# A change to a kernel

A Trainium2 kernel in raw Bass. Each change is traced through the code before it is run; then its result is given, and at the end why.

## The inputs

The reference program's inputs, by name, type and shape:

~~~text
x: float32 [6250, 256]
src: int32 [206250]
dst: int32 [206250]
edge_weight: float32 [206250]
L0_gnn_W: float32 [2, 256, 256]
L0_gnn_bias: float32 [256]
L0_ffn_gate_w: float32 [256, 16]
L0_ffn_gate_b: float32 [16]
L0_ffn_w1: float32 [16, 256, 512]
L0_ffn_b1: float32 [16, 512]
L0_ffn_w2: float32 [16, 512, 256]
L0_ffn_b2: float32 [16, 256]
L0_ffn_gamma: float32 [256]
L0_ffn_beta: float32 [256]
~~~

## The kernel

This version passes the check below. Parts that the changes do not touch are left out, as marked.

~~~python
from contextlib import ExitStack
import concourse.bass as bass
from concourse import mybir
ALU = mybir.AluOpType
ACT = mybir.ActivationFunctionType
AX_X = mybir.AxisListType.X
F32 = mybir.dt.float32
I32 = mybir.dt.int32
U32 = mybir.dt.uint32
P = 128
N = 6250
D = 256
DH = D // P
NE = 206250
EPS = 1e-5
W = -(-N // P)
LASTR = N - (W - 1) * P
NP = W * P
AS = 64
DUMMY = AS - 1
FIRST = 44
LC = 33
COLS = 1612
TWIN = 60
SUB = 17
FIRST_SUB = 6
CB = 3
EXT = FIRST + 2 * TWIN
LEAD = 4
ZAHEAD = 6
ZS = 6
ZEROS = 7 * P
assert COLS * P >= NE and SUB * TWIN <= 1024
def chunk_at(c):
    return 0 if c == 0 else FIRST + LC * (c - 1)
def chunk_cols(c):
    return FIRST if c == 0 else min(LC, COLS - chunk_at(c))
def subs_of(c):
    first = FIRST_SUB if c == 0 else 0
    starts = ([0] if first else []) + list(range(first, chunk_cols(c), SUB)) + [chunk_cols(c)]
    return [(j, k - j) for j, k in zip(starts, starts[1:])]
def subs_before(c):
    return sum(len(subs_of(k)) for k in range(c))
def puts_through(c, n):
    return sum(chunk_cols(k) for k in range(c % n, c + 1, n))
# ... lines 46 to 51 left out
PADS = END1 - REAL1
PAD_SRC = DUMMY * P
PAD_DST = NP - 1
CK = 125
CL = NE // CK
CHALO = TWIN + 1
FAR = 682.0
assert CK * CL == NE
LG = 7
LGS = W // LG
assert LG * LGS == W
PAIRS = -(-W // 2)
WIDE = 3
BLOCK_US = 0.434
POOL_US = 1.265
POOL_T0 = 38.0
LANDING = 12.2
ROWS_T0 = 177.0
FULL = 26
def windows_of(a):
    return [v for v in (2 * a, 2 * a + 1) if v < W]
def plan_columns():
    def ready(w):
        return POOL_T0 + POOL_US * (chunk_at(w + 1) if w + 1 < W else COLS) + LANDING
    free = ROWS_T0
    level = [2 * a for a in range(PAIRS)]
    after = []
    for w in range(W):
        free = max(free, ready(w)) + (W + w) * BLOCK_US
        jobs = []
        until = ready(w + 1) + (3.0 if w < FULL else 24.0) if w + 1 < W else 0.0
        pairs = [a for a in range(PAIRS) if 2 * a + 1 <= w]
        while pairs:
            a = min(pairs, key=lambda a: (level[a], a))
# ... lines 86 to 96 left out
COLUMNS, LEVEL = plan_columns()
SLOTS = 8
PIECE = 7
ORDER = [a for k in range(PAIRS // 2) for a in (PAIRS - 1 - k, k)] + [PAIRS // 2]
assert sorted(ORDER) == list(range(PAIRS)) and ORDER[0] == PAIRS - 1
W2_Y = 8
assert all(max(2 * a, n) >= 4 * W2_Y for a, n in enumerate(LEVEL))
X = 16
F = 512
FH = F // P
CAP = -(-N // P) * P + P
STEPS = (2 * N + X * (P - 1) + X) // P
SPARE = STEPS - -(-2 * N // P)
NSLOT = X * CAP + SPARE * P
ROW = D + 2
XR = 8
TG = 4
FILLS = X + SPARE
MROWS = 2 * NP + FILLS * P
assert STEPS <= P
FG = 6
SIZES = [2, 4, 6, 6, 6, 6, 6, 6, 4, 2]
FGS = [(sum(SIZES[:k]), n) for k, n in enumerate(SIZES)]
FGS.insert(2, (W - 1, 1))
assert sum(SIZES) == W - 1
ROUND = 8388608.0
def wait(eng, sem, value):
    if isinstance(value, int) and value <= 0:
        return
    eng.wait_ge(sem, value)
def wait_apart(eng, always, sem, value):
    if not isinstance(value, int):
        value = eng.to_reg(value)
    eng.wait_ge(always, 1)
    wait(eng, sem, value)
def tok_shape(i):
    v = windows_of(ORDER[i])
    return (LASTR if v[-1] == W - 1 else P), len(v)
def column_blocks(a, s0, s1):
    return [(v, range(max(s0, v), s1)) for v in windows_of(a)]
def last_blocks(a):
    return [(v, max(v, LEVEL[a])) for v in windows_of(a)]
def last_pieces(a):
    return [(v, s, min(W, s + PIECE)) for v, s0 in last_blocks(a) for s in range(s0, W, PIECE)]
def build(nc, x, src, dst, edge_weight, gnn_w, gnn_bias, gate_w, gate_b, w1, b1, w2, b2, gamma, beta, out):
    ctx = ExitStack()
    with ctx:
        def sb(name, shape, dt=F32):
            return ctx.enter_context(nc.sbuf_tensor(name, shape, dt))
        def bank(name):
            return ctx.enter_context(nc.psum_tensor(name, [P, 512], F32))
        def sem(name):
            return ctx.enter_context(nc.semaphore(name))
        def sems(name, n):
            return [sem(f"{name}{i}") for i in range(n)]
        def dram(name, shape, dt=F32):
            return nc.dram_tensor(name, shape, dt).ap()
# ... lines 154 to 156 left out
        ends1 = dram("ends1", (3, END1), I32)
        slot_in = dram("slot_in", (NSLOT, ROW))
        blank = dram("blank", (FILLS * P, ROW))
        moe_out = dram("moe_out", (MROWS, D))
        RING = SLOTS * PIECE * P
        room = sb("room", [P, RING + 2 * W * D])
        G = sb("G", [P, W, D])
        ring = [room[:, i * PIECE * P:(i + 1) * PIECE * P] for i in range(SLOTS)]
        YZ = room[:, RING:].rearrange("p (h w d) -> p h w d", h=2, w=W)
        W2_AT = RING + W * D - W2_Y * FH * D
        w2_sb = room[:, W2_AT:W2_AT + X * FH * D].rearrange("p (a d) -> p a d", d=D)
        TOK_AT = W2_AT + X * FH * D
        def yz(s):
            return YZ[:, :, W - 1 - s, :]
        def parts(base):
            used = [base]
            def part(n):
                used[0] += n
                return room[:, used[0] - n:used[0]]
            return part
# ... lines 177 to 205 left out
        FR = 4
# ... lines 207 to 215 left out
        def tokens_sb(name, n):
            return sb(name, [P, n, X])
        logits = tokens_sb("logits", 2)
        chosen = [tokens_sb(f"chosen{b}", 4) for b in range(2)]
        both = [tokens_sb(f"both{b}", 2) for b in range(2)]
# ... lines 221 to 228 left out
        step_cum = used[:, P + 3 * X:P + 4 * X]
        step_row = used[0:1, 2 * P:4 * P].bitcast(I32)
        fill_row = used[0:1, 4 * P + 2 * D:4 * P + 2 * D + X].bitcast(I32)
        gamma_sb = used[:, 4 * P:4 * P + D]
# ... lines 233 to 248 left out
        slow_i = sb("slow_i", [P, 1], I32)
        bias_sb = sb("bias_sb", [P, D])
        gate_w_sb = sb("gate_w_sb", [P, DH, X])
        gate_b_sb = sb("gate_b_sb", [P, X])
        b1_sb = sb("b1_sb", [P, X * FH])
        stats = sb("stats", [P, LG, 6])
        tok_mv = [sb(f"tok_mv{b}", [P, FG, 2]) for b in range(2)]
        tok_small = [sb(f"tok_small{b}", [P, 6, FG]) for b in range(2)]
        top_v = sb("top_v", [P, 2, 8])
        top_i = sb("top_i", [P, 2, 8], U32)
        top_f = sb("top_f", [P, 2, 2])
        gaps = sb("gaps", [P, 2 * PAIRS])
        pos_f = sb("pos_f", [P, 4])
        pos_t = [sb(f"pos_t{b}", [P, 4], I32) for b in range(2)]
        ids = sb("ids", [P, W, 2], I32)
        fill_ids = sb("fill_ids", [P, FILLS], I32)
        step_f = sb("step_f", [P, 4])
        done = sb("done", [P, 1])
        root_early = sb("root_early", [P, 1])
        s_src = sb("s_src", [P, 1], I32)
        s_dst = sb("s_dst", [P, 1], I32)
        s_w = sb("s_w", [P, 1])
        s_f = sb("s_f", [P, 5])
        s_at = sb("s_at", [P, 1], I32)
        s_val = sb("s_val", [P, 1])
        row_bank = [bank("row0"), bank("row1")]
        col_bank = [bank(f"col{i}") for i in range(CB)]
        mine_bank = bank("mine")
        eq = ctx.enter_context(nc.psum_tensor("eq", [P, 1024], F32))
        turn, small = eq[:, 0:512], eq[:, 512:1024]
        mix_bank = [[row_bank[0], row_bank[1], col_bank[0]], [col_bank[1], col_bank[2], mine_bank]]
        def mix_at(g, m, r):
            return mix_bank[g % 2][m // 2][0:r, (m % 2) * D:(m % 2 + 1) * D]
        def gate_at(i, r, m, n):
            return row_bank[0][0:r, (2 * (i % 2) + m) * X:(2 * (i % 2) + m + n) * X]
        iotas = sem("iotas")
        fills = sem("fills")
        consts_ready = sem("consts_ready")
        params_in = sem("params_in")
        gw_in = sem("gw_in")
        affine_in = sem("affine_in")
        ends_copied = sem("ends_copied")
        ends1_copied = sem("ends1_copied")
        dst_in = sem("dst_in")
        bad_ready = sem("bad_ready")
        bad_summed = sem("bad_summed")
        slow_known = sem("slow_known")
        x_in = sems("x_in", LGS)
        ln_var = sem("ln_var")
        ln_sd = sem("ln_sd")
        ln_scaled = sem("ln_scaled")
        ln_applied = sem("ln_applied")
        xn_turned = sem("xn_turned")
        xnT_kept = sem("xnT_kept")
        xn_projected = sem("xn_projected")
        yz_kept = sem("yz_kept")
        ext_in = sems("ext_in", 3)
        deduped = sem("deduped")
        zeroed = sems("zeroed", ZS)
        put = sems("put", 4)
        a_in = sems("a_in", SLOTS)
        a_used = sem("a_used")
        y_kept = sem("y_kept")
        row_kept = sem("row_kept")
        col_kept = sem("col_kept")
        slow_in = sems("slow_in", 5)
        slow_sel = sem("slow_sel")
        slow_summed = sem("slow_summed")
        slow_put = sem("slow_put")
# ... lines 318 to 324 left out
        tok_gated = sem("tok_gated")
        tok_chosen = sem("tok_chosen")
# ... lines 327 to 360 left out
        def as_row(a):
            return a.rearrange("(a n) -> a n", a=1)
        def as_column(a):
            return a.rearrange("(p a) -> p a", a=1)
        def rows_of(a, first, n):
            return a[first * P:(first + n) * P, :].rearrange("(w p) d -> p w d", p=P)
        def over(t, offset, dims):
            return bass.AP(t.tensor, t.offset + offset, [list(t.ap[0])] + dims)
        def edge_rows(a, c):
            return bass.AP(a.tensor, a.offset + chunk_at(c) * P - TWIN, [[chunk_cols(c), P], [1, chunk_cols(c) + 2 * TWIN]])
        def end_rows(a, c):
            width = a.shape[1]
            return bass.AP(a.tensor, a.offset, [[chunk_cols(c), P], [width, 3], [1, chunk_cols(c) + 2 * TWIN]])
        def load_ext(eng, c):
            e = ext[c % 3]
            n = chunk_cols(c) + 2 * TWIN
            wait(eng, deduped, subs_before(c - 2))
            if c in (0, W - 1):
                eng.dma_start(e[:, :, 0:n], end_rows(ends0 if c == 0 else ends1, c)).then_inc(ext_in[c % 3], 48)
            else:
                for k, a in enumerate((src, dst, edge_weight)):
                    view = edge_rows(a, c)
                    target = e[:, k, 0:n].bitcast(F32) if k == 2 else e[:, k, 0:n]
                    eng.dma_start(target, view).then_inc(ext_in[c % 3], 16)
        def fill_window(eng, w, run=224):
            wait(eng, zeroed[w % ZS], 16 * (w // ZS))
            eng.dma_start(adj_w[w, :, 0:W * P].rearrange("p (a b) -> p a b", b=run),
                          over(zeros[:, :], 0, [[0, W * P // run], [1, run]])).then_inc(zeroed[w % ZS], 16)
        def blank_spare(eng):
            eng.dma_start(slot_in[X * CAP:NSLOT, :], blank[X * P:FILLS * P, :]).then_inc(spare_blank, 16)
        def blank_tail(eng, e):
            at = eng.value_load(fill_row[0:1, e:e + 1], min_val=e * CAP, max_val=e * CAP + CAP - P)
            eng.dma_start(slot_in[bass.ds(at, P), :], blank[e * P:(e + 1) * P, :]).then_inc(tails_blank[e // TG], 16)
        def piece_of(v, s0, s1):
            return adj_w[v, :, s0 * P:s1 * P]
        def expert_of(eng, s):
            return eng.value_load(step_row[0:1, P + s:P + s + 1], min_val=0, max_val=X - 1)
        def load_w1(eng, s, e):
            eng.dma_start(w1_r[s % 4], w1[bass.ds(e, 1)].rearrange("e (k p) f -> p (e k) f", p=P)).then_inc(w1_in[s % 4], 16)
        def ring_count():
            used = [0]
            def take():
                used[0] += 1
                return used[0] - 1
            return take
        @block.sync
        def _(sp):
            for k, a in enumerate((src, dst, edge_weight)):
                target = ends0[k:k + 1, TWIN:END0]
                sp.dma_start(target.bitcast(F32) if k == 2 else target, as_row(a[0:REAL0])).then_inc(ends_copied, 16)
            pad3 = pad_i[:, :].rearrange("a (k n) -> a k n", k=3)
            sp.wait_ge(fills, 1)
# ... lines 413 to 424 left out
            for k, a in enumerate((src, dst, edge_weight)):
                target = ends1[k:k + 1, 0:REAL1]
                sp.dma_start(target.bitcast(F32) if k == 2 else target, as_row(a[END1_E:NE])).then_inc(ends1_copied, 16)
            sp.dma_start(ends1[:, REAL1:END1].rearrange("(a k) n -> a k n", a=1), pad3[:, :, 0:PADS]).then_inc(ends1_copied, 16)
            sp.wait_ge(fills, 2)
# ... lines 430 to 437 left out
            sp.wait_ge(slow_known, 1)
            slow = sp.value_load(slow_i[0:1, 0:1], min_val=0, max_val=1)
            with sp.If(slow):
                sp.wait_ge(ends1_copied, 64)
                def load_tile(k, parts3):
                    for n, (target, a) in enumerate(((s_src, parts3[0]), (s_dst, parts3[1]), (s_w, parts3[2]))):
                        sp.dma_start(target[:], as_column(a)).then_inc(slow_in[n], 16)
                    for n in range(2):
                        sp.dma_start(s_rowi[n], as_row(parts3[n]).partition_broadcast(P)).then_inc(slow_in[3 + n], 16)
# ... lines 447 to 450 left out
                    load_tile(k, [a[bass.ds(k * P, P)] for a in (src, dst, edge_weight)])
                sp.wait_ge(slow_stored, 16 * (NE // P))
                at = NE // P * P - END1_E
                rest = [ends1[k, at:at + P] for k in range(3)]
                load_tile(NE // P, [rest[0], rest[1], rest[2].bitcast(F32)])
            sp.wait_ge(yz_kept, W)
            sp.wait_ge(ends1_copied, 64)
            take = ring_count()
            def next_slot():
                i = take()
                wait(sp, a_used, i - SLOTS + 1)
                return ring[i % SLOTS], a_in[i % SLOTS]
            for w in range(W):
                sp.wait_ge(put[w % 4], 16 * puts_through(w, 4))
                for s in range(0, W, PIECE):
                    slot, arrived = next_slot()
                    sp.dma_start(slot, piece_of(w, s, s + PIECE)).then_inc(arrived, 16)
                for a, s0, s1 in COLUMNS[w]:
                    slot, arrived = next_slot()
                    sp.dma_start(slot[:, 0:2 * (s1 - s0) * P].rearrange("p (n k) -> p n k", n=2),
                                 adj_w[2 * a:2 * a + 2, :, s0 * P:s1 * P].rearrange("n p k -> p n k")).then_inc(arrived, 16)
            for i, a in enumerate(ORDER):
                for v, s0, s1 in last_pieces(a):
                    slot, arrived = next_slot()
                    sp.dma_start(slot[:, 0:(s1 - s0) * P], piece_of(v, s0, s1)).then_inc(arrived, 16)
                if i == 1:
                    sp.wait_ge(a_used, W * (W // PIECE) + sum(len(jobs) for jobs in COLUMNS))
                    for target, row in ((gamma_sb, gamma), (beta_sb, beta)):
                        sp.dma_start(target, as_row(row).partition_broadcast(P)).then_inc(affine_in, 16)
                if 1 <= i <= X // 2:
                    e = 2 * (i - 1)
                    sp.dma_start(w2_sb[:, e * FH:(e + 2) * FH, :], w2[e:e + 2].rearrange("e (k p) d -> p (e k) d", p=P)).then_inc(w2_in, 16)
            sp.wait_ge(a_used, take())
            sp.wait_ge(tails_known, 1)
            for e in (0, 1, 4, 5, 8, 9):
                blank_tail(sp, e)
            sp.wait_ge(steps_ready, 1)
            sp.wait_ge(spare_blank, 16)
            for b in range(3):
                sp.wait_ge(tok_scattered[b], 16 * sum(2 * tok_shape(i)[1] for i in range(b, PAIRS, 3)))
            for s in range(STEPS):
                if s % TG == 0 and s < X:
                    sp.wait_ge(tails_blank[s // TG], 16 * TG)
                if s == 3:
                    for e in (12, 13):
                        blank_tail(sp, e)
                at = sp.value_load(step_row[0:1, s:s + 1], min_val=0, max_val=NSLOT - P)
                e = expert_of(sp, s)
                x8 = s % XR
                wait(sp, y_out[s % 4], 16 * ((s - XR) // 4 + 1))
                sp.dma_start(xs[x8], slot_in[bass.ds(at, P), :]).then_inc(xs_in[x8], 16)
                sp.dma_start(b2_r[x8], b2[bass.ds(e, 1), :].partition_broadcast(P)).then_inc(b2_in[x8], 16)
                if s >= 4:
                    sp.wait_ge(up_done, s - 3)
                    load_w1(sp, s, e)
            for u in range(4):
                sp.wait_ge(y_out[u], 16 * len(range(u, STEPS, 4)))
            for g, (i, n) in enumerate(FGS):
                u = g % FR
                wait(sp, mixed, g - FR + 1)
                for k, y in enumerate((y_a, y_b)):
                    r = LASTR if i == W - 1 else P
                    by_row = moe_out[k * NP:(k + 1) * NP, :].rearrange("(p w) d -> p w d", w=W)
                    sp.dma_start(y[u][0:r, 0:n, :], by_row[0:r, i:i + n, :]).then_inc(m_in[u], 16)
            for u in range(FR):
                sp.wait_ge(stored[u], 16 * len(range(u, len(FGS), FR)))
        @block.gpsimd
        def _(pool):
            exact = True
            pool.iota(diff_id, [[-1, P]], base=0, channel_multiplier=1, allow_small_or_imprecise_dtypes=exact).then_inc(iotas, 1)
            pool.iota(need[:], [[P, W - 1]], base=P, channel_multiplier=0, allow_small_or_imprecise_dtypes=exact).then_inc(iotas, 1)
            pool.iota(spare_at[:], [[64, 2], [1, FIRST]], base=DUMMY * P, channel_multiplier=AS * P, allow_small_or_imprecise_dtypes=exact).then_inc(iotas, 1)
            pool.iota(col_id[:], [[1, X]], base=0, channel_multiplier=0, allow_small_or_imprecise_dtypes=exact).then_inc(iotas, 1)
            pool.iota(row_id[:], [[0, 1]], base=0, channel_multiplier=1, allow_small_or_imprecise_dtypes=exact).then_inc(iotas, 1)
            pool.iota(slot_base[:], [[CAP, X]], base=0, channel_multiplier=0, allow_small_or_imprecise_dtypes=exact).then_inc(iotas, 1)
            pool.iota(ids[:], [[1, W], [NP, 2]], base=0, channel_multiplier=W, allow_small_or_imprecise_dtypes=exact).then_inc(iotas, 1)
            pool.iota(fill_ids[:], [[P, FILLS]], base=2 * NP, channel_multiplier=1, allow_small_or_imprecise_dtypes=exact).then_inc(iotas, 1)
            pool.wait_ge(slow_known, 1)
            slow = pool.value_load(slow_i[0:1, 0:1], min_val=0, max_val=1)
            with pool.If(slow):
                for w in range(W - ZS, W):
                    pool.wait_ge(zeroed[w % ZS], 16 * (w // ZS + 1))
                with pool.Fori(0, NE // P + 1) as k:
                    wait_apart(pool, consts_ready, slow_put, k + 1)
                    pool.indirect_dma_start(adj[:, :], bass.IndirectOffsetOnAxis(ap=s_at[:, 0:1], axis=0),
                                            s_val[:, 0:1], None, compute_op=ALU.add).then_inc(slow_stored, 16)
                    wait_apart(pool, consts_ready, slow_stored, 16 * k + 16)
# ... lines 538 to 541 left out
            with pool.Else():
                for c in range(W):
                    for w in range(2) if c == 0 else range(c + 1, min(W, c + 2)):
                        pool.wait_ge(zeroed[w % ZS], 16 * (w // ZS + 1))
                    if c >= 2:
                        pool.wait_ge(put[(c - 2) % 4], 16 * puts_through(c - 2, 4))
                    sub_at = {j: n for n, (j, m) in enumerate(subs_of(c))}
                    for j in range(chunk_cols(c)):
# ... lines 550 to 552 left out
                        pool.indirect_dma_start(adj[:, :], bass.IndirectOffsetOnAxis(ap=idx_all[:, col:col + 1], axis=0),
                                                tot_all[:, col:col + 1], None).then_inc(put[c % 4], 16)
            for i in range(PAIRS):
                b = i % 3
                pool.wait_ge(tok_placed, i + 1)
                pool.wait_ge(tok_copied, i + 1)
                for n, v in enumerate(windows_of(ORDER[i])):
                    r = LASTR if v == W - 1 else P
                    for k in range(2):
                        pool.indirect_dma_start(slot_in[:, :], bass.IndirectOffsetOnAxis(ap=pos_t[i % 2][0:r, 2 * n + k:2 * n + k + 1], axis=0),
# ... lines 563 to 569 left out
        def _(act):
# ... lines 571 to 581 left out
            for g in range(LGS):
                last = g == LGS - 1
                n = LG - 1 if last else LG
                act.dma_start(G[:, g * LG:g * LG + n, :], rows_of(x, g * LG, n)).then_inc(x_in[g], 16)
                if last:
                    act.dma_start(G[0:LASTR, W - 1, :], x[(W - 1) * P:N, :]).then_inc(x_in[g], 16)
            def ln_root(g):
                act.wait_ge(ln_var, g + 1)
                act.activation(ln_small[:, 1, g * LG:(g + 1) * LG], ln_small[:, 0, g * LG:(g + 1) * LG], ACT.Sqrt).then_inc(ln_sd, 1)
            def apply(w):
                act.wait_ge(ln_scaled, w // LG + 1)
                wait(act, xn_turned, w - 1)
                act.activation(xn[w % 2], G[:, w, :], ACT.Identity, scale=ln_small[:, 4, w:w + 1],
                               bias=ln_small[:, 5, w:w + 1]).then_inc(ln_applied, 1)
            def keep_turned(w):
                act.wait_ge(xn_turned, w + 1)
                wait(act, xn_projected, w - 1)
                act.copy(xnT[w % 2], col_bank[w % 2][:, 0:D].rearrange("p (k t) -> p k t", t=P)).then_inc(xnT_kept, 1)
            def keep_projected(w):
                act.wait_ge(xn_projected, w + 1)
                act.copy(yz(w), row_bank[w % 2][:, :].rearrange("p (h d) -> p h d", h=2)).then_inc(yz_kept, 1)
            ln_root(0)
            apply(0)
# ... lines 605 to 617 left out
            act.wait_ge(slow_known, 1)
            slow = act.value_load(slow_i[0:1, 0:1], min_val=0, max_val=1)
            with act.If(slow):
                for w in range(ZAHEAD, W):
# ... lines 622 to 628 left out
            with act.Else():
                for c in range(LEAD + 1, W):
                    if c == W - 1:
                        act.wait_ge(ends1_copied, 64)
                    load_ext(act, c)
                    if c + 1 < W:
                        fill_window(act, c + 1)
                    if c == LEAD + 8:
                        act.wait_ge(blank_out, 48)
                        blank_spare(act)
            def tok_root(i):
                r, n = tok_shape(i)
                act.wait_ge(tok_var, i + 1)
                act.activation(tok_small[i % 2][0:r, 1, 0:n], tok_small[i % 2][0:r, 0, 0:n], ACT.Sqrt).then_inc(tok_sd, 1)
            def tok_norm(i):
                r, n = tok_shape(i)
                act.wait_ge(tok_scaled, i + 1)
                wait(act, tok_scattered[i % 3], 16 * sum(2 * tok_shape(k)[1] for k in range(i % 3, i, 3)))
                for k, signal in enumerate((tok_t, tok_copied)):
                    for m in range(n):
                        last = act.activation(tt[i % 3][0:r, m, k, 0:D], G[0:r, 2 * ORDER[i] + m, :], ACT.Identity,
                                              scale=tok_small[i % 2][0:r, 4, m:m + 1], bias=tok_small[i % 2][0:r, 5, m:m + 1])
                    last.then_inc(signal, 1)
            def tok_raise(i):
                r, n = tok_shape(i)
                act.wait_ge(tok_chosen, i + 1)
                act.activation(gaps[0:r, 2 * i:2 * i + n], gaps[0:r, 2 * i:2 * i + n], ACT.Exp).then_inc(tok_raised, 1)
            def tok_keep_turned(i):
                r, n = tok_shape(i)
                act.wait_ge(t_turned, i + 1)
                wait(act, tok_gated, i - 1)
                act.copy(tT[i % 2][:, 0:2 * n, 0:r], turn[:, :].rearrange("p (k t) -> p k t", t=P)[:, 0:2 * n, 0:r]).then_inc(tT_kept, 1)
            act.wait_ge(row_kept, W)
            for i in range(PAIRS + 2):
                if i >= 2:
                    tok_raise(i - 2)
                if i < PAIRS:
                    act.activation(root_early[:], ones[:, 0:1], ACT.Sqrt)
                if 1 <= i <= PAIRS:
                    tok_keep_turned(i - 1)
                if i < PAIRS:
                    tok_root(i)
                    tok_norm(i)
            def keep_xs(s):
                act.wait_ge(xs_turned, s + 1)
                wait(act, up_done, s - 1)
                act.copy(xsT[s % 2], turn[:, 0:D].rearrange("p (k t) -> p k t", t=P)).then_inc(xs_kept, 1)
            def keep_h(s):
                e = expert_of(act, s)
                act.wait_ge(up_done, s + 1)
                wait(act, down_done, s - 1)
                for c in range(FH):
                    last = act.activation(hT[s % 2][:, c, :], row_bank[s % 2][:, c * P:(c + 1) * P], ACT.Relu,
                                          bias=b1_sb[:, bass.ds(e * FH + c, 1)])
                last.then_inc(h_kept, 1)
            act.wait_ge(tails_known, 1)
            for e in (2, 3, 6, 7):
                blank_tail(act, e)
            act.wait_ge(steps_ready, 1)
            for s in range(2):
                load_w1(act, s, expert_of(act, s))
            for e in (10, 11):
                blank_tail(act, e)
            keep_xs(0)
            act.wait_ge(xs_in[1], 16)
            for s in range(2, 4):
                load_w1(act, s, expert_of(act, s))
            keep_h(0)
            keep_xs(1)
            for e in (14, 15):
                blank_tail(act, e)
            for s in range(STEPS):
                if s + 1 < STEPS:
                    keep_h(s + 1)
                if s + 2 < STEPS:
                    keep_xs(s + 2)
            for g, (i, n) in enumerate(FGS):
                r = LASTR if i == W - 1 else P
                act.wait_ge(var_known, g + 1)
                act.activation(tok_small[g % 2][0:r, 1, 0:n], tok_small[g % 2][0:r, 0, 0:n], ACT.Sqrt).then_inc(sd_known, 1)
                act.wait_ge(out_ready, g + 1)
                if i == W - 1:
                    act.dma_start(out[i * P:N, :], o_t[g % FR][0:r, 0, :]).then_inc(stored[g % FR], 16)
                else:
                    act.dma_start(rows_of(out, i, n), o_t[g % FR][:, 0:n, :]).then_inc(stored[g % FR], 16)
        @block.vector
        def _(dve):
            pad3 = pad_i[:, :].rearrange("a (k n) -> a k n", k=3)
            for k, value in enumerate((PAD_SRC, PAD_DST, 0)):
                dve.memset(pad3[:, k, :], value)
            dve.memset(dst_all[96:CK, CL:CL + CHALO], PAD_DST)
            dve.drain()
            dve.memset(done[:], 0.0).then_inc(fills, 1)
            dve.memset(zeros[:], 0.0).then_inc(fills, 1)
            dve.memset(G[:, W - 1, :], 0.0).then_inc(fills, 1)
            dve.memset(ones[:], 1.0)
            dve.memset(bad[:], 0.0)
            dve.wait_ge(iotas, 8)
            dve.tensor_scalar(ident[:], diff_id, 0.0, None, ALU.is_equal)
            dve.tensor_scalar(tri_eye[:, X:2 * X], diff_id[0:X, 0:X], 0.0, None, ALU.is_equal)
            dve.tensor_scalar(tri_eye[:, 0:X], diff_id[0:X, 0:X], 0.0, None, ALU.is_le)
            dve.tensor_scalar(below[:], diff_id, 0.0, None, ALU.is_lt)
            dve.drain()
            dve.memset(done[:], 0.0).then_inc(consts_ready, 1)
            dve.wait_ge(dst_in, 48)
            dve.tensor_tensor(dst_gap[0:CK, :], dst_all[0:CK, 1:CL + 1], dst_all[0:CK, 0:CL], ALU.subtract)
            dve.tensor_tensor(dst_far[0:CK, :], dst_all[0:CK, CHALO:CL + CHALO], dst_all[0:CK, 0:CL], ALU.subtract)
            dve.tensor_tensor(base_rowf[:, 0, :], base_row[:, :], need[:, :], ALU.subtract)
            dve.drain()
            dve.tensor_scalar(base_rowf[:, 1, :], base_rowf[:, 0, :], 0.0, None, ALU.is_lt)
            dve.tensor_reduce(bad[0:CK, 0:1], dst_gap[0:CK, :], AX_X, ALU.min)
# ... lines 740 to 751 left out
            dve.tensor_scalar(slow_i[:], small[:, 0:1], 0.0, None, ALU.is_gt).then_inc(slow_known, 1)
            def make_index(at, s, d, t0, t1, t2):
                dve.tensor_scalar(t0, s, P - 1, 13, ALU.bitwise_and, ALU.logical_shift_left)
                dve.tensor_scalar(t1, d, P - 1, None, ALU.bitwise_and)
                dve.tensor_scalar(t2, d, 7, 20, ALU.logical_shift_right, ALU.logical_shift_left)
                dve.tensor_scalar(at, s, 7, 7, ALU.logical_shift_right, ALU.logical_shift_left)
                dve.drain()
                dve.tensor_tensor(t0, t0, t1, ALU.bitwise_or)
                dve.tensor_tensor(t2, t2, at, ALU.bitwise_or)
                dve.drain()
                return dve.tensor_tensor(at, t0, t2, ALU.bitwise_or)
            def dedupe(c):
                e, n = ext[c % 3], chunk_cols(c)
# ... lines 765 to 791 left out
            def refine(small_, r, c0, c1):
                v, sd, a, t, s, z = (small_[0:r, k, c0:c1] for k in range(6))
                dve.drain()
                dve.tensor_tensor(t, a, a, ALU.mult)
                dve.drain()
                dve.tensor_tensor(t, t, v, ALU.mult)
                dve.drain()
                dve.tensor_scalar(t, t, -0.5, 1.5, ALU.mult, ALU.add)
                dve.drain()
                return dve.tensor_tensor(s, a, t, ALU.mult)
            def shift(small_, mv, r, c0, c1):
                dve.drain()
                return dve.scalar_tensor_tensor(out=small_[0:r, 5, c0:c1], in0=mv[0:r, c0:c1, 0], scalar=-1.0, in1=small_[0:r, 4, c0:c1],
                                                op0=ALU.mult, op1=ALU.mult)
            def ln_measure(g):
                dve.drain()
                dve.wait_ge(x_in[g], 32 if g == LGS - 1 else 16)
                for k in range(LG):
                    dve.bn_stats(stats[:, k, :], G[:, g * LG + k, :])
                dve.drain()
                for k in range(LG):
                    dve.bn_aggr(ln_mv[:, g * LG + k, :], stats[:, k, :])
                dve.drain()
                cols = slice(g * LG, (g + 1) * LG)
                dve.tensor_scalar(ln_small[:, 0, cols], ln_mv[:, cols, 1], EPS, None, ALU.add).then_inc(ln_var, 1)
            def ln_scale(g):
                dve.wait_ge(ln_sd, g + 1)
                dve.reciprocal(ln_small[:, 2, g * LG:(g + 1) * LG], ln_small[:, 1, g * LG:(g + 1) * LG])
                refine(ln_small, P, g * LG, (g + 1) * LG)
                shift(ln_small, ln_mv, P, g * LG, (g + 1) * LG).then_inc(ln_scaled, 1)
# ... lines 822 to 838 left out
            dedupe(3)
            slow = dve.value_load(slow_i[0:1, 0:1], min_val=0, max_val=1)
            with dve.If(slow):
                with dve.Fori(0, NE // P + 1) as k:
# ... lines 843 to 866 left out
            def add_bias(g, row):
                if row is beta_sb:
                    dve.wait_ge(affine_in, 32)
                dve.drain()
                g_all = G[:, g * LG:(g + 1) * LG, :]
                dve.tensor_tensor(g_all, g_all, over(row[:, :], 0, [[0, LG], [1, D]]), ALU.add)
            summed = [0]
            def pieces(n):
                summed[0] += n
                return summed[0]
            def keep_row(w):
                dve.drain()
                dve.wait_ge(a_used, pieces(W // PIECE))
                dve.tensor_tensor(yz(w)[:, 0, :], row_bank[w % 2][:, D:2 * D], yz(w)[:, 0, :], ALU.add).then_inc(y_kept, 1)
                if w > 0:
                    dve.tensor_tensor(G[:, w, :], row_bank[w % 2][:, 0:D], G[:, w, :], ALU.add).then_inc(row_kept, 1)
                else:
                    dve.engine_nop().then_inc(row_kept, 1)
            def keep_column(q, a, n, count):
                dve.drain()
                dve.wait_ge(a_used, pieces(count))
                g_pair = G[:, 2 * a:2 * a + n, :]
                return dve.tensor_tensor(g_pair, col_bank[q % CB][:, 0:n * D].rearrange("p (n d) -> p n d", d=D), g_pair, ALU.add).then_inc(col_kept, 1)
# ... lines 890 to 917 left out
            def tok_choose(i):
# ... lines 919 to 946 left out
                last.then_inc(tok_chosen, 1)
            def tok_place(i):
                r, n = tok_shape(i)
                rows = tt[i % 3][0:r, 0:n, :, :]
                dve.drain()
                dve.wait_ge(tok_raised, i + 1)
                dve.tensor_scalar(den[0:r, 0:n], gaps[0:r, 2 * i:2 * i + n], 1.0, None, ALU.add)
                dve.wait_ge(tok_copied, i + 1)
                dve.tensor_copy(rows[:, :, :, D].bitcast(I32), ids[0:r, 2 * ORDER[i]:2 * ORDER[i] + n, :])
                dve.wait_ge(tok_ranked, i + 1)
                dve.tensor_tensor(place[0:r, 0:n, :], small[0:r, 64:64 + n * X].rearrange("p (n e) -> p n e", e=X),
                                  over(slot_base[0:r, :], 0, [[0, n], [1, X]]), ALU.add)
                dve.drain()
                dve.reciprocal(rows[:, :, 0, D + 1], den[0:r, 0:n])
                dve.tensor_tensor(placed[0:r, 0:2 * n, :].rearrange("p (n k) e -> p n k e", k=2),
                                  chosen[i % 2][0:r, 0:2 * n, :].rearrange("p (n k) e -> p n k e", k=2),
                                  over(place[0:r, :, :], 0, [[X, n], [0, 2], [1, X]]), ALU.mult)
                dve.drain()
                dve.tensor_tensor(rows[:, :, 1, D + 1], gaps[0:r, 2 * i:2 * i + n], rows[:, :, 0, D + 1], ALU.mult)
                dve.tensor_reduce(pos_f[0:r, 0:2 * n], placed[0:r, 0:2 * n, :], AX_X, ALU.add)
                dve.drain()
                if i >= 2:
                    dve.wait_ge(tok_scattered[(i - 2) % 3], 16 * sum(2 * tok_shape(k)[1] for k in range((i - 2) % 3, i - 1, 3)))
                dve.tensor_copy(pos_t[i % 2][0:r, 0:2 * n], pos_f[0:r, 0:2 * n]).then_inc(tok_placed, 1)
            dve.memset(routed[0][:, :, :], 0.0)
            for i in range(PAIRS + 1):
                if i < PAIRS:
                    tok_measure(i, q + i)
                if i >= 2:
                    tok_place(i - 2)
                if i >= 1:
                    tok_choose(i - 1)
            dve.drain()
            dve.memset(done[:], 0.0).then_inc(counted, 1)
            def tiles_of(target, counts):
                dve.tensor_scalar(target, counts, 1.0 / P, (P - 1.0) / P - 0.498, ALU.mult, ALU.add)
                dve.drain()
                dve.tensor_scalar(target, target, ROUND, None, ALU.add)
                dve.drain()
                return dve.tensor_scalar(target, target, -ROUND, 1.0, ALU.add, ALU.max)
            dve.wait_ge(counted, 2)
            dve.tensor_tensor(fill_row, row_bank[1][0:1, 3 * P:3 * P + X], slot_base[0:1, :], ALU.add)
            dve.drain()
            dve.memset(done[:], 0.0).then_inc(tails_known, 1)
            tiles_of(tiles_T[:, :], row_bank[1][0:X, 0:P]).then_inc(tiles_ready, 1)
            tok_place(PAIRS - 1)
            dve.wait_ge(cumulated, 1)
            dve.tensor_copy(tiles_C, row_bank[1][:, 2 * P:2 * P + 2 * X])
            dve.drain()
            dve.tensor_scalar(step_cmp, tiles_C[:, 0:X], row_id[:], None, ALU.is_le)
            dve.drain()
            dve.tensor_tensor(step_cum, step_cmp, tiles_C[:, X:2 * X], ALU.mult)
            dve.tensor_reduce(step_f[:, 0:1], step_cmp, AX_X, ALU.add)
            dve.drain()
            dve.tensor_reduce(step_f[:, 1:2], step_cum, AX_X, ALU.add)
            dve.drain()
            dve.tensor_tensor(step_f[:, 2:3], row_id[:], step_f[:, 1:2], ALU.subtract)
            dve.tensor_scalar(step_f[:, 3:4], step_f[:, 0:1], float(CAP), None, ALU.mult)
            dve.drain()
            dve.scalar_tensor_tensor(out=step_f[:, 3:4], in0=step_f[:, 2:3], scalar=float(P), in1=step_f[:, 3:4], op0=ALU.mult, op1=ALU.add)
            dve.tensor_scalar(step_f[:, 0:1], step_f[:, 0:1], X - 1.0, None, ALU.min)
            dve.drain()
            dve.memset(done[:], 0.0).then_inc(steps_found, 1)
            dve.wait_ge(steps_turned, 1)
            dve.tensor_copy(step_row[:, :], small[0:1, 0:2 * P])
            dve.drain()
            dve.memset(done[:], 0.0).then_inc(steps_ready, 1)
            for s in range(STEPS):
                u, x8 = s % 4, xs[s % XR]
                dve.wait_ge(xs_in[s % XR], 16 * (s // XR + 1))
                dve.wait_ge(b2_in[s % XR], 16 * (s // XR + 1))
                dve.tensor_tensor(xb[s % 2], x8[:, 0:D], b2_r[s % XR], ALU.add)
                dve.drain()
                dve.tensor_scalar(xb[s % 2], xb[s % 2], x8[:, D + 1:D + 2], None, ALU.mult)
                dve.drain()
                wait(dve, y_out[u], 16 * (s // 4))
                dve.wait_ge(down_done, s + 1)
                dve.scalar_tensor_tensor(out=ys[u], in0=col_bank[s % 2][:, 0:D], scalar=x8[:, D + 1:D + 2], in1=xb[s % 2],
                                         op0=ALU.mult, op1=ALU.add).then_inc(ys_kept, 1)
                if s % 8 == 7 and s // 8 < LGS:
                    add_bias(s // 8, beta_sb)
            for g, (i, n) in enumerate(FGS):
                u, r = g % FR, (LASTR if i == W - 1 else P)
                small_, mv = tok_small[g % 2], tok_mv[g % 2]
                v, a, t, sc = (small_[0:r, k, 0:n] for k in (0, 2, 3, 4))
# ... lines 1032 to 1040 left out
                def invert():
                    dve.wait_ge(sd_known, g + 1)
                    dve.reciprocal(a, small_[0:r, 1, 0:n])
# ... lines 1044 to 1063 left out
        def _(pe):
# ... lines 1065 to 1067 left out
            def turn_xn(w):
                pe.wait_ge(ln_applied, w + 1)
                wait(pe, xnT_kept, w - 1)
                for k in range(DH):
                    last = pe.transpose(col_bank[w % 2][:, k * P:(k + 1) * P], xn[w % 2][:, k * P:(k + 1) * P], ident[:])
                last.then_inc(xn_turned, 1)
            def project(w):
                pe.wait_ge(xnT_kept, w + 1)
                wait(pe, yz_kept, w - 1)
                for k in range(DH):
                    last = pe.matmul(row_bank[w % 2][:, :], xnT[w % 2][:, k, :], gw[:, k, :, :].rearrange("p h d -> p (h d)"),
                                     start=(k == 0), stop=(k == DH - 1))
                last.then_inc(xn_projected, 1)
# ... lines 1081 to 1086 left out
            pe.wait_ge(slow_known, 1)
            slow = pe.value_load(slow_i[0:1, 0:1], min_val=0, max_val=1)
            with pe.If(slow):
                with pe.Fori(0, NE // P + 1) as k:
# ... lines 1091 to 1096 left out
            def next_slot():
                i = take()
                pe.wait_ge(a_in[i % SLOTS], 16 * (i // SLOTS + 1))
                return ring[i % SLOTS]
            def sum_row(w):
                wait(pe, row_kept, w - 1)
                for s0 in range(0, W, PIECE):
                    slot = next_slot()
                    for s in range(s0, s0 + PIECE):
                        block_ = slot[:, (s - s0) * P:(s - s0 + 1) * P]
                        if s < w:
                            wait(pe, y_kept, s + 1)
                            last = pe.matmul(row_bank[w % 2][:, :].rearrange("p (h d) -> p h d", h=2), block_, yz(s),
                                             start=(s == 0), stop=(s == W - 1))
                        else:
                            last = pe.matmul(row_bank[w % 2][:, D:2 * D], block_, yz(s)[:, 1, :], start=(s == 0), stop=(s == W - 1))
                    last.then_inc(a_used, 1)
            def sum_column(q, a, s0, s1):
                slot = next_slot()
                wait(pe, col_kept, q - CB + 1)
                pe.wait_ge(y_kept, s1)
                for n, (v, blocks) in enumerate(column_blocks(a, s0, s1)):
                    for s in blocks:
                        at = (n * (s1 - s0) + s - s0) * P
                        last = pe.matmul(col_bank[q % CB][:, n * D:(n + 1) * D], slot[:, at:at + P], yz(s)[:, 0, :],
                                         start=(s == blocks[0]), stop=(s == blocks[-1]))
                last.then_inc(a_used, 1)
# ... lines 1124 to 1143 left out
            def turn_t(i):
                r, n = tok_shape(i)
                pe.wait_ge(tok_t, i + 1)
                wait(pe, tT_kept, i)
                for m in range(n):
                    for k in range(DH):
                        last = pe.transpose(turn[:, (m * DH + k) * P:(m * DH + k) * P + r], tt[i % 3][0:r, m, 0, k * P:(k + 1) * P], ident[0:r, 0:r])
                last.then_inc(t_turned, 1)
            def gate(i):
                r, n = tok_shape(i)
                pe.wait_ge(tT_kept, i + 1)
                wait(pe, tok_chosen, i - 1)
                for m in range(n):
                    for k in range(DH):
                        last = pe.matmul(gate_at(i, r, m, 1), tT[i % 2][:, m * DH + k, 0:r], gate_w_sb[:, k, :],
                                         start=(k == 0), stop=(k == DH - 1))
                last.then_inc(tok_gated, 1)
            def rank(i):
                r, n = tok_shape(i)
                pe.wait_ge(tok_chosen, i + 1)
                wait(pe, tok_placed, i)
                target = small[0:r, 64:64 + n * X]
                pe.matmul(target, below[0:r, 0:r], both[i % 2][0:r, 0:n, :].rearrange("p n e -> p (n e)"), start=True, stop=False)
                pe.matmul(target, ones[:, 0:r], routed[i % 2][:, 0:n, :].rearrange("p n e -> p (n e)"), start=False, stop=True).then_inc(tok_ranked, 1)
            pe.wait_ge(params_in, 64)
            for i in range(PAIRS + 2):
                if i < PAIRS:
                    sum_last(q + i, ORDER[i], i - 2)
                elif i == PAIRS:
                    gate(i - 2)
                if 1 <= i <= PAIRS:
                    turn_t(i - 1)
                if i == PAIRS:
                    gate(i - 1)
                if 2 <= i <= PAIRS:
                    rank(i - 2)
            pe.wait_ge(counted, 1)
            pe.matmul(row_bank[1][0:1, 3 * P:3 * P + X], ones[:, 0:1], routed[PAIRS % 2][:, 0, :], start=True, stop=True)
            pe.matmul(row_bank[1][0:X, 0:P], routed[PAIRS % 2][:, 0, :], ones[:], start=True, stop=True).then_inc(counted, 1)
            rank(PAIRS - 1)
            pe.wait_ge(tiles_ready, 1)
            pe.matmul(row_bank[1][:, 2 * P:2 * P + 2 * X], tiles_T[:, :], tri_eye[:, :], start=True, stop=True).then_inc(cumulated, 1)
            pe.wait_ge(steps_found, 1)
            pe.wait_ge(tok_placed, PAIRS)
            pe.transpose(small[0:1, 0:P], step_f[:, 3:4], ident[:])
            pe.transpose(small[0:1, P:2 * P], step_f[:, 0:1], ident[:]).then_inc(steps_turned, 1)
            def turn_xs(s):
                pe.wait_ge(xs_in[s % XR], 16 * (s // XR + 1))
                wait(pe, xs_kept, s)
                for k in range(DH):
                    last = pe.transpose(turn[:, k * P:(k + 1) * P], xs[s % XR][:, k * P:(k + 1) * P], ident[:])
                last.then_inc(xs_turned, 1)
            def up(s):
                wait(pe, h_kept, s - 1)
                pe.wait_ge(xs_kept, s + 1)
                pe.wait_ge(w1_in[s % 4], 16 * (s // 4 + 1))
                for c in range(FH):
                    for k in range(DH):
                        last = pe.matmul(row_bank[s % 2][:, c * P:(c + 1) * P], w1_r[s % 4][:, k, c * P:(c + 1) * P], xsT[s % 2][:, k, :],
                                         start=(k == 0), stop=(k == DH - 1))
                last.then_inc(up_done, 1)
            def down(s):
                e = expert_of(pe, s)
                wait(pe, ys_kept, s - 1)
                pe.wait_ge(h_kept, s + 1)
                for c in range(FH):
                    last = pe.matmul(col_bank[s % 2][:, 0:D], hT[s % 2][:, c, :], w2_sb[:, bass.ds(e * FH + c, 1), :],
                                     start=(c == 0), stop=(c == FH - 1))
                last.then_inc(down_done, 1)
            pe.wait_ge(steps_ready, 1)
            pe.wait_ge(w2_in, 64)
            turn_xs(0)
            up(0)
            turn_xs(1)
# ... lines 1218 to 1223 left out
            for g, (i, n) in enumerate(FGS):
                u, r = g % FR, (LASTR if i == W - 1 else P)
                pe.wait_ge(m_in[u], 32 * (g // FR + 1))
                wait(pe, mix_used, g - 1)
# ... lines 1228 to 1231 left out
_INS = ["x", "src", "dst", "edge_weight", "L0_gnn_W", "L0_gnn_bias", "L0_ffn_gate_w", "L0_ffn_gate_b", "L0_ffn_w1",
        "L0_ffn_b1", "L0_ffn_w2", "L0_ffn_b2", "L0_ffn_gamma", "L0_ffn_beta"]
def kernel(**inputs):
# ... lines 1235 to 1239 left out
    for name in _INS:
        a = np.ascontiguousarray(inputs[name])
        arrays[f"in_{name}"] = a
        args.append(nc.dram_tensor(f"in_{name}", a.shape, mybir.dt.from_np(a.dtype), kind="ExternalInput").ap())
    args.append(nc.dram_tensor("out", (N, D), F32, kind="ExternalOutput").ap())
# ... lines 1245 to 1248 left out
~~~

## The check

Each version is built for the chip and then run in the instruction-level simulator with its race detector on. The run must end, and the outputs must be finite and agree with the reference within bounds. A version can fail by a data race, a semaphore race, a deadlock, NaN or inf, wrong values, a read of memory that it has not written, or a refusal by the build. The simulator fills memory that was never written with NaN and refuses most reads of bytes that still belong to an earlier tile.

## Change 1, to the kernel above

~~~diff
--- before.py
+++ after.py
@@ -482,24 +482,28 @@
                     sp.dma_start(w2_sb[:, e * FH:(e + 2) * FH, :], w2[e:e + 2].rearrange("e (k p) d -> p (e k) d", p=P)).then_inc(w2_in, 16)
             sp.wait_ge(a_used, take())
             sp.wait_ge(tails_known, 1)
-            for e in (0, 1, 4, 5, 8, 9):
+            for e in (0, 1, 4, 5):
                 blank_tail(sp, e)
+            def slot_and_expert(s):
+                return sp.value_load(step_row[0:1, s:s + 1], min_val=0, max_val=NSLOT - P), expert_of(sp, s)
             sp.wait_ge(steps_ready, 1)
+            first_step = slot_and_expert(0)
             sp.wait_ge(spare_blank, 16)
             for b in range(3):
                 sp.wait_ge(tok_scattered[b], 16 * sum(2 * tok_shape(i)[1] for i in range(b, PAIRS, 3)))
             for s in range(STEPS):
                 if s % TG == 0 and s < X:
                     sp.wait_ge(tails_blank[s // TG], 16 * TG)
-                if s == 3:
-                    for e in (12, 13):
+                if s in (4, 6):
+                    for e in (2 * s, 2 * s + 1):
                         blank_tail(sp, e)
-                at = sp.value_load(step_row[0:1, s:s + 1], min_val=0, max_val=NSLOT - P)
-                e = expert_of(sp, s)
+                at, e = slot_and_expert(s) if s else first_step
                 x8 = s % XR
                 wait(sp, y_out[s % 4], 16 * ((s - XR) // 4 + 1))
                 sp.dma_start(xs[x8], slot_in[bass.ds(at, P), :]).then_inc(xs_in[x8], 16)
                 sp.dma_start(b2_r[x8], b2[bass.ds(e, 1), :].partition_broadcast(P)).then_inc(b2_in[x8], 16)
+                if s == 1:
+                    load_w1(sp, s, e)
                 if s >= 4:
                     sp.wait_ge(up_done, s - 3)
                     load_w1(sp, s, e)
@@ -660,11 +664,13 @@
                 act.copy(tT[i % 2][:, 0:2 * n, 0:r], turn[:, :].rearrange("p (k t) -> p k t", t=P)[:, 0:2 * n, 0:r]).then_inc(tT_kept, 1)
             act.wait_ge(row_kept, W)
             for i in range(PAIRS + 2):
+                if i == PAIRS:
+                    tok_keep_turned(i - 1)
                 if i >= 2:
                     tok_raise(i - 2)
                 if i < PAIRS:
                     act.activation(root_early[:], ones[:, 0:1], ACT.Sqrt)
-                if 1 <= i <= PAIRS:
+                if 1 <= i < PAIRS:
                     tok_keep_turned(i - 1)
                 if i < PAIRS:
                     tok_root(i)
@@ -685,23 +691,21 @@
             for e in (2, 3, 6, 7):
                 blank_tail(act, e)
             act.wait_ge(steps_ready, 1)
-            for s in range(2):
-                load_w1(act, s, expert_of(act, s))
-            for e in (10, 11):
-                blank_tail(act, e)
+            load_w1(act, 0, expert_of(act, 0))
             keep_xs(0)
             act.wait_ge(xs_in[1], 16)
-            for s in range(2, 4):
-                load_w1(act, s, expert_of(act, s))
+            load_w1(act, 2, expert_of(act, 2))
             keep_h(0)
+            load_w1(act, 3, expert_of(act, 3))
             keep_xs(1)
-            for e in (14, 15):
-                blank_tail(act, e)
             for s in range(STEPS):
                 if s + 1 < STEPS:
                     keep_h(s + 1)
                 if s + 2 < STEPS:
                     keep_xs(s + 2)
+                if s in (0, 1):
+                    for e in (10 + 4 * s, 11 + 4 * s):
+                        blank_tail(act, e)
             for g, (i, n) in enumerate(FGS):
                 r = LASTR if i == W - 1 else P
                 act.wait_ge(var_known, g + 1)
@@ -984,12 +988,12 @@
                 dve.tensor_scalar(target, target, ROUND, None, ALU.add)
                 dve.drain()
                 return dve.tensor_scalar(target, target, -ROUND, 1.0, ALU.add, ALU.max)
+            tok_place(PAIRS - 1)
             dve.wait_ge(counted, 2)
             dve.tensor_tensor(fill_row, row_bank[1][0:1, 3 * P:3 * P + X], slot_base[0:1, :], ALU.add)
             dve.drain()
             dve.memset(done[:], 0.0).then_inc(tails_known, 1)
             tiles_of(tiles_T[:, :], row_bank[1][0:X, 0:P]).then_inc(tiles_ready, 1)
-            tok_place(PAIRS - 1)
             dve.wait_ge(cumulated, 1)
             dve.tensor_copy(tiles_C, row_bank[1][:, 2 * P:2 * P + 2 * X])
             dve.drain()
@@ -1177,10 +1181,10 @@
                     gate(i - 1)
                 if 2 <= i <= PAIRS:
                     rank(i - 2)
+            rank(PAIRS - 1)
             pe.wait_ge(counted, 1)
             pe.matmul(row_bank[1][0:1, 3 * P:3 * P + X], ones[:, 0:1], routed[PAIRS % 2][:, 0, :], start=True, stop=True)
             pe.matmul(row_bank[1][0:X, 0:P], routed[PAIRS % 2][:, 0, :], ones[:], start=True, stop=True).then_inc(counted, 1)
-            rank(PAIRS - 1)
             pe.wait_ge(tiles_ready, 1)
             pe.matmul(row_bank[1][:, 2 * P:2 * P + 2 * X], tiles_T[:, :], tri_eye[:, :], start=True, stop=True).then_inc(cumulated, 1)
             pe.wait_ge(steps_found, 1)
~~~

### Trace

1. Hunks in order.
 - SP: the pre-step tails shrink to experts 0, 1, 4, 5. `first_step` is loaded before the `spare_blank` wait. Tails 8, 9 move to s=4 and 12, 13 to s=6. `load_w1` for s=1 comes onto this queue (`w1_r[1]`, `w1_in[1]`).
 - ACT token loop: at i=25, `tok_keep_turned(24)` goes before `tok_raise(23)` (`turn`, `tT`, `gaps`).
 - ACT steps: it loads w1 for 0, 2, 3 only, with 3 after `keep_h(0)`. Tails 10, 11 and 14, 15 go to loop trips 0 and 1.
 - DVE: `tok_place(24)` moves before the `counted` wait, `fill_row` and `tiles_T`.
 - PE: `rank(24)` moves before the `counted` wait (`small`, `row_bank[1]`).

2. Tail coverage. The 16 experts now are SP 0, 1, 4, 5; ACT 2, 3, 6, 7; SP 8, 9 (s=4, 2*s=8) and 12, 13 (s=6); ACT 10, 11 (10+4*0) and 14, 15 (10+4*1). Each appears once. Groups of TG=4: `tails_blank[0]` gets 0-3, [1] gets 4-7, [2] gets 8-11, [3] gets 12-15. Each reaches exactly 64, the value of `sp.wait_ge(tails_blank[s // TG], 16 * TG)`. Only the full sum meets the wait, so no subset of increments can stand in for another.

3. Can a step read an expert's tail before it is blanked? `tiles_of` ends in `ALU.max` with 1.0, so each expert owns at least one step and step s belongs to an expert no higher than s. Steps 0-3 need group 0, steps 4-7 group 1, steps 8-11 group 2. The waits stand at s=0, 4, 8, 12, before the xs load. Spare steps begin at 16 or later, after all four waits. Each tail lies inside `e * CAP` to `e * CAP + CAP`, so a late tail of expert 8 touches no row that steps 0-7 read. The moved writes remain ordered before their readers.

4. Can the late tails deadlock? SP at s=8 needs tails 10, 11. ACT issues them after `keep_h(1)` and `keep_xs(2)`. These need `up_done` 2, `xs_turned` 3 and `up_done` 1, thus xs rows 0, 1, 2 and w1 of 0 and 1, all issued by SP at s<=2 or by ACT earlier. At s=12 SP needs 14, 15, after `keep_h(2)` and `keep_xs(3)`: `up_done` 3, `down_done` 1, `xs_turned` 4. All feed from SP trips 0-3 and ACT's w1 0, 2. SP at s=4 waits `up_done` 1, at s=7 `up_done` 4; none needs a tail above 7. At s=8 `y_out[0]` reaches 16 from step 0's output. No cycle appears. Part of the PE step loop is left out; its printed neighbours depend only on these semaphores.

5. Is `fill_row` still intact at its later reads? It sits at `used[0:1, 4*P + 2*D ...]`, 1024 to 1039. `step_row` is 256 to 511, `gamma_sb` 512 to 767. The `step_cum` columns are 176 to 191. DVE's printed writes during the steps go to `xb`, `ys` and G. Old code also read it inside the step phase, at s==3. No printed write lands there.

6. w1 ring. Slot 0 is filled by ACT s=0 then SP s=4 behind `up_done` 1; `up(0)` waits `w1_in[0]` at 16, so the second increment follows the first wait. Slot 1: SP s=1, then SP s=5 behind `up_done` 2. Slots 2 and 3: ACT, then SP s=6 and s=7 behind `up_done` 3 and 4. Could SP's slot 1 load overwrite memory still in use? SP has passed `a_used`, `steps_ready` and all three `tok_scattered` waits, which is stronger than ACT had before. ACT's load of slot 2 keeps `act.wait_ge(xs_in[1], 16)`, and slot 3 follows it on that queue.

7. ACT start-up. `keep_xs(0)` needs xs 0; `keep_h(0)` needs `up(0)`, which needs `w1_in[0]` and `xs_kept` 1, both earlier. w1 3 after `keep_h(0)` is not needed by `up(0)`. `up(1)` waits for slot 1, which SP supplies without waiting for anything that ACT does after its `steps_ready` wait. It runs on.

8. `first_step`: both value loads follow `sp.wait_ge(steps_ready, 1)`, and DVE drains its `step_row` copy before that increment. `slot_and_expert(s) if s else first_step` uses the pair only at 0. For s=1, `e` is the current expert. Bounds are unchanged.

9. Token loop at i=25. Does `tok_keep_turned(24)` need `tok_raise(23)`? It waits `t_turned` 25 and `tok_gated` 23. PE at i=25 runs `gate(23)` (`tT_kept` 24, `tok_chosen` 22), then `turn_t(24)` (`tok_t` 25, `tT_kept` 24), then `gate(24)`, and only then `rank(23)`. `tT_kept` 24 came from ACT i=24, and `tok_t` 25 from `tok_norm(24)` there. DVE's choices through index 21 precede its i=25 `tok_place(23)`, which is what waits for the raise. So the copy completes, then the raise, and the cycle is absent. `tT[0]` was last read by `gate(22)`, covered by `tok_gated` 23.

10. `rank(24)` first. It waits `tok_chosen` 25 and `tok_placed` 24. DVE at i=25 does `tok_place(23)` then `tok_choose(24)`, so both arrive before DVE stops. The second wait also proves DVE's read of `small` for 23 is finished. `counted` 1 is incremented by DVE before `tok_place(24)`, so PE reaches its matmuls afterwards.

11. `tok_place(24)` first. It needs `tok_raised` 25 (ACT i=26, after `tok_chosen` 25), `tok_copied` 25, `tok_scattered[1]` for the scatters through index 22, and `tok_ranked` 25, now before any `counted` wait on PE. While DVE reads `small` (second bank of `eq`), PE writes `row_bank[1]`, another bank; bank collisions are per bank and quadrant, as the Trainium skill's PSUM page states. PE's next write to `small` is behind `tok_placed` 25 and `steps_found`.

12. `row_bank[1]` afterwards: DVE waits `counted` 2, reads both parts, and PE writes it again only behind `tiles_ready`, whose increment follows the reads and drains. `tiles_C` is still behind `cumulated`. Did the moved `tok_place` carry a needed drain? `tiles_T` goes to PE through the completion increment, and DVE reads back only PE's result. No dependent pair loses its drain. `slot_base` and `chosen` are read-only here. `tok_choose` is left out in part; its final increment still guards `both` and `routed`.

13. Forecast: nothing breaks in the printed order. The riskiest new access is the late blanking of experts 8-15 beside the step reads, closed by `sp.wait_ge(tails_blank[s // TG], 16 * TG)` and the one-tile minimum. The exchange of `rank(24)` and `counted` closes by `tok_placed` and the separate banks. The version should pass.

Verdict before the run: it passes the check (chance of passing: 88 in 100).

### Result

The version failed with a data race.

~~~text
PsumBankConflict: PSUM bank conflict (core 0): PE WRITE(row0) and the earlier DVE READ(row0) both use PSUM bank 0, partitions 0-31, and nothing orders them: the earlier instruction is DVE instruction #2407 and engine PE is only synchronized with DVE instructions through #2398.
Prior Instruction I-22359 : DVE TensorTensor wait:S[tok_gated]>=24 out=[dt.float32@logits_set:[[32, 128], [1, 32]]] in=[dt.float32@row0_set+32:[[512, 128], [1, 32]], dt.float32@gate_b_sb_set:[[16, 128], [0, 2], [1, 16]]] op=AluOpType.add 
Current Instruction I-30660 :  PE Matmult wait:S[tok_chosen]>=23 out=[dt.float32@row0_set:[[512, 128], [1, 16]]] in=[dt.float32@gate_w_sb_set:[[32, 128], [1, 16]], dt.float32@room_set+31000:[[32256, 128], [1, 128]]] start_tensor_calc=True stop_tensor_calc=False tile_size=(128, 128) tile_position=(0, 0) 
~~~

## Trying a fix

The PE write is the first matmul of `gate(24)`: column 0 of `row0`, `tok_chosen` at 23. The DVE read, at offset 32 behind `tok_gated` 24, is `tok_choose(23)` adding the gate bias. Different columns, one bank. Its own wait proves only choice 22. Before the change ACT ran `tok_raise(23)`, which waits `tok_chosen` 24, ahead of `tok_keep_turned(24)`; `tT_kept` 25 thus carried choice 23's completion to PE. The `if i == PAIRS:` hunk put the copy first and cut that path; step 9 checked `tT` and cycles, not this bank. A repair can order choice i-1 before `gate(i)`. Waiting for i in `gate` does so without undoing the ACT exchange, and states what all earlier gates got only through ACT. `rank` already waits for `tok_placed` i.

~~~diff
--- before.py
+++ after.py
@@ -1157,5 +1157,5 @@
                 r, n = tok_shape(i)
                 pe.wait_ge(tT_kept, i + 1)
-                wait(pe, tok_chosen, i - 1)
+                wait(pe, tok_chosen, i)
                 for m in range(n):
                     for k in range(DH):
~~~

`gate(24)` now waits for `tok_chosen` 24, whose increment follows the DVE read of `row0`. No cycle is seen: choice 23 needs `tok_gated` 24 from `gate(23)`, which PE issues earlier, and `tok_place(22)` needs `rank(22)` from PE's previous trip. Earlier gates already had this order through `tok_raise`. The remaining risk is a second fault in the late tails, the w1 loads or the moved `rank(24)`, some of whose neighbours are left out. Chance of passing: 87 in 100.

The patched version passed the check.

The run confirms that waiting for `tok_chosen` i in `gate` cures the race, though the patched version was not run on a chip. It gives up only the overlap of `gate(24)` with choice 23; the ACT exchange stays. The cause's "all earlier gates got only through ACT" is false: PE's `rank(i - 1)`, one trip before `gate(i)`, already waited for `tok_chosen` i. Only `gate(24)` precedes its `rank(23)`. The calls of `gate` before index 23 are not printed; their place is taken from the argument `i - 2` of `sum_last`, which is left out.

## Why change 1 failed

The Trainium skill's PSUM page gives the rule that decides: two engines must not access one bank and quadrant at once, even at disjoint columns. `tok_raise` ahead of `tok_keep_turned` protected the last gate; PE's own `rank` also protected the earlier ones. An overlap on a chip raises `PSUM_COLLISION` and can give DVE wrong logits. The chip case was not run.

The trace in hindsight. Step 9 went wrong. It asked only whether `tok_keep_turned(24)` needs `tok_raise(23)`, and closed with "the cycle is absent" and the reuse of `tT[0]`. It never asked what `tT_kept` 25 had implied for the bank that `gate(24)` writes, although it listed `gate(24)` ahead of `rank(23)`, the order that leaves this gate without the wait in `rank`.

The printed code showed all but the DVE read, which lies in the left-out part of `tok_choose`; the message supplies it. `gate_at` names `row_bank[0]` for every index, and `wait(pe, tok_chosen, i - 1)` falls one choice short of `act.wait_ge(tok_chosen, i + 1)` in `tok_raise(23)`. Step 11 applied the bank rule to `small` against `row_bank[1]`, but no step applied it to `row_bank[0]`. Step 1 did not list that bank for the ACT hunk.

Step 13's claim that nothing breaks in the printed order falls with step 9.

To carry over. When a semaphore-raising instruction moves ahead of a wait on the same engine, list every consumer of that semaphore and check what the skipped wait had proved for it. Check PSUM by whole bank and quadrant, since ping-pong columns inside one bank do not separate PE writes from DVE reads.
